# A change to a kernel

A Trainium2 kernel in raw Bass for eight cores. Each change is traced through the code before it is run; then its result is given, and at the end why.

## The inputs

From the reference program:

~~~python
kernel_name = 'mk_metaformer_d1_conv_nchw256_r2_6f81c8'
~~~

The reference program's inputs, by name, type and shape, before any split over the cores:

~~~text
x: float32 [4, 128, 32, 256]
L0_conv_Wq: float32 [256, 256]
L0_conv_bq: float32 [256]
L0_conv_Wk: float32 [256, 256]
L0_conv_W1: float32 [16, 128]
L0_conv_W2: float32 [128, 16]
L0_ffn_Wr: float32 [128, 8]
L0_ffn_br: float32 [8]
L0_ffn_W1: float32 [8, 128, 128]
L0_ffn_b1: float32 [8, 128]
L0_ffn_g1: float32 [8, 128]
L0_ffn_be1: float32 [8, 128]
L0_ffn_m1: float32 [8, 128]
L0_ffn_v1: float32 [8, 128]
L0_ffn_W2: float32 [8, 128, 128]
L0_ffn_b2: float32 [8, 128]
L0_ffn_g2: float32 [8, 128]
L0_ffn_be2: float32 [8, 128]
L0_ffn_m2: float32 [8, 128]
L0_ffn_v2: float32 [8, 128]
L0_ffn_Wo: float32 [8, 128, 128]
L0_ffn_bo: float32 [8, 128]
~~~

## The kernel

This version passes the check below. Parts that the changes do not touch are left out, as marked.

~~~python
from contextlib import ExitStack
import numpy as np
import concourse.bass as bass
from concourse import mybir
F32 = mybir.dt.float32
F32R = mybir.dt.float32r
ALU = mybir.AluOpType
ACT = mybir.ActivationFunctionType
AX_X = mybir.AxisListType.X
CORES = 8
P = 128
B, C, T, F = 4, 128, 32, 256
HEADS = 8
HD = F // HEADS
R = 16
E = 8
FH = F // P
TL = P // HD
TQ = T // TL
N = T * HD
BANK = 512
HALVES = N // BANK
PAIR = 2
CPB = TQ // PAIR
NCH = B * CPB
TPC = HEADS * PAIR
RING = 4
UNITS = B * E * HALVES
UPB = E * HALVES
WHOLE = UPB // 2
STORE = 32
OUT_SLOTS = 4
SPLIT_LAG = 6
LEAD = 5
LN_C_EPS = 1e-6
LN_T_EPS = 1e-5
BN_EPS = 1e-3
SCALE = float(HD) ** -0.5
LN_EXP_TABLES = "natural_log_exp_and_others"
CONST_COLS = (P, HD, P)
CONST_AT = np.cumsum((0,) + CONST_COLS).tolist()
STATS_PARTS = 4
VECTOR_STEPS = ("prm_var", "centre_weights", "stats", "var", "centre", "k_copy", "top", "gate_sum", "se_relu", "gate", "x1",
                "norm_t", "xn_low", "logits_add", "low1", "route_shift", "route_share")
POOL_STEPS = ("params", "fold", "low_weights", "pick", "xn_first")
SCALAR_STEPS = ("prm_root", "high_weights", "root", "q_copy", "exp", "se_exp", "attn_T_copy", "root_t", "x1_copy", "xn_rest",
                "xn_copy", "relu1", "relu2", "route_exp", "route_copy")
TENSOR_STEPS = ("prepare", "sum", "proj", "scores", "key_rows", "se1", "se2", "attn_T", "values", "x1_T", "xn_T", "logits",
                "layer1", "layer2", "route_T")
PLAN = {
# ... lines 51 to 107 left out
    "layer2": (31, 37, 44, 51, 55, 58, 62, 65, 67, 73, 77, 80, 85, 89, 92, 94, 98, 101, 104, 106, 108, 111, 115, 119,
        122, 124, 126, 130, 132, 135, 137, 138),
    "route_T": (129,),
}
def in_order(steps):
    return [(s, i) for _, s, i in sorted((place, s, i) for s in steps for i, place in enumerate(PLAN[s]) if place is not None)]
def rest_steps():
    steps, weighed, added, n = [], 0, 0, UNITS - STORE
    def add(upto, seconds):
        nonlocal weighed, added
        while added < min(upto, seconds if seconds == UNITS else seconds - SPLIT_LAG):
            while weighed < min(added + 1 + LEAD, seconds):
                steps.append(("weigh", weighed))
                weighed += 1
            steps.append((3, added))
            added += 1
    add(1, STORE)
    for i in range(n):
        u = STORE + i
        goal = 1 + (UNITS - 1) * (i + 1) // n
        if u + 1 < UNITS:
            steps.append((1, u + 1))
        add(added + (goal - added) // 2, u)
        steps.append((2, u))
        add(goal, u)
    add(UNITS, UNITS)
    return steps
REST = rest_steps()
def build_program(bacc):
    nc = bacc.Bacc("TRN2", target_bir_lowering=False, num_devices=CORES)
    def dram(name, shape, kind="ExternalInput"):
        return nc.dram_tensor(name, shape, F32, kind=kind)
    x_pos = dram("x_pos", [NCH, P, HEADS * C * PAIR]).ap()
    x_own_in = dram("x_own_in", [P, B, TQ, C]).ap()
# ... lines 142 to 156 left out
    with ctx:
        def sem(name):
            return ctx.enter_context(nc.semaphore(name))
        def scope():
            s = ExitStack()
            def sb(name, shape, dt=F32):
                return s.enter_context(nc.sbuf_tensor(name, shape, dt))
            return s, sb
        whole, sb = scope()
# ... lines 166 to 170 left out
        w_hi = [sb(f"w{n}_hi", [P, E, P], F32R) for n in range(2)]
        w_lo = [sb(f"w{n}_lo", [P, E, P], F32R) for n in range(2)]
# ... lines 173 to 177 left out
        b2_col = sb("b2_col", [P, E])
        bo = sb("bo_sb", [E, C])
        ps = ctx.enter_context(nc.psum_tensor("ps", [P, 8, BANK], F32))
        s_p, sb = scope()
# ... lines 182 to 187 left out
        s_h, sb = scope()
        ctx.enter_context(s_h)
        h2 = [sb(f"h2_{i}", [P, BANK]) for i in reversed(range(STORE))][::-1]
        s_a, sb = scope()
# ... lines 192 to 236 left out
        wr = sb("wr_sb", [C, E])
        wr_centred = sb("wr_centred", [C, E])
        s_a.close()
        s_d, sb = scope()
        h2_hi = sb("h2_hi", [P, OUT_SLOTS, BANK], F32R)
        h2_lo = sb("h2_lo", [P, OUT_SLOTS, BANK], F32R)
        wo_raw = sb("wo_raw", [P, E, P])
        w_hi.append(sb("wo_hi", [P, E, P], F32R))
        w_lo.append(sb("wo_lo", [P, E, P], F32R))
        route_T = sb("route_T", [E, N])
        w_buf = sb("w_buf", [P, E, N])
        bo_sum = sb("bo_sum", [C, N])
        s_d.close()
# ... lines 250 to 252 left out
        def bank1(u):
            return (1, 7)[u % 2]
        def bank2(u):
            return 2 if u < STORE or u % 2 == 0 else 0
        def before(bank, u):
            return max((v for v in range(u) if bank(v) == bank(u)), default=-1)
        def acc(b, j):
            return ps[:, 3 + 2 * (b % 2) + j]
        def tile(i):
            return tok_ps[:, i // 4, (i % 4) * C:(i % 4 + 1) * C]
        def logits_ps(b):
            bank = tok_ps[:, 0] if b < B - 1 else ps[:, 0]
            return bank[:, 0:TQ * E].rearrange("p (i e) -> p i e", e=E)
        def head(h):
            return att_ps[:, h // 4, (h % 4) * C:(h % 4 + 1) * C]
        def place(u):
            return u // UPB, u % UPB // HALVES, u % HALVES
        def columns(j):
            return slice(j * BANK, (j + 1) * BANK)
        def weighed_by_pool(u):
            return u % 2 == 1
        x_loaded = [sem(f"x_loaded{i}") for i in range(RING)]
        small_loaded = sem("small_loaded")
        consts_loaded = sem("consts_loaded")
        prm_loaded = sem("prm_loaded")
        w_loaded = [sem(f"w_loaded{n}") for n in range(3)]
        chan_loaded = [sem(f"chan_loaded{b}") for b in range(B)]
# ... lines 280 to 294 left out
        xm_ready = sem("xm_ready")
# ... lines 296 to 331 left out
        route_T_loaded = sem("route_T_loaded")
        route_loaded = [sem(f"route_loaded{e}") for e in range(E)]
# ... lines 334 to 343 left out
        w_lo_ready = sem("w_lo_ready")
        z1_full = sem("z1_full")
        h1_ready = sem("h1_ready")
        h1_hi_ready = sem("h1_hi_ready")
        h1_lo_ready = sem("h1_lo_ready")
        z2_full = sem("z2_full")
        h2_ready = sem("h2_ready")
        weighed_dve = sem("weighed_dve")
        weighed_pool = sem("weighed_pool")
        h2_hi_ready = sem("h2_hi_ready")
        h2_lo_ready = sem("h2_lo_ready")
        acc_added = sem("acc_added")
        bo_loaded = sem("bo_loaded")
        bo_sum_full = sem("bo_sum_full")
        bo_sum_ready = sem("bo_sum_ready")
        bo_added = sem("bo_added")
        out_ready = sem("out_ready")
        out_stored = sem("out_stored")
        K_FIRST = HEADS // FH // 2
        Q_COPIES = FH + HEADS // FH - K_FIRST
        XN_FIRST = TQ // 2
        SMALL = 6
        W1, W2, WO = range(3)
        BO_AT = 10
        def chunk_view(k):
            return ring[:, k % RING].rearrange("p (h c j) -> p h c j", h=HEADS, j=PAIR)
        def wait(eng, signal, value):
            if value > 0:
                eng.wait_ge(signal, value)
        def newton_step(eng, link, v, y, t, out_, signal):
            link(eng.tensor_tensor(t, v, y, ALU.mult))
            link(eng.tensor_tensor(t, t, y, ALU.mult))
            link(eng.tensor_scalar(t, t, -0.5, 1.5, ALU.mult, ALU.add))
            eng.tensor_tensor(out_, y, t, ALU.mult).then_inc(signal, 1)
        def wait_read1(eng, u):
            if 0 <= u < WHOLE:
                eng.wait_ge(h1_ready, u + 1)
            elif u >= WHOLE:
                eng.wait_ge(h1_lo_ready, u - WHOLE + 1)
        def weighed(u):
            return (weighed_pool, u // 2 + 1) if weighed_by_pool(u) else (weighed_dve, u // 2 + 1)
        def weigh(eng, u, signal):
            b, e, j = place(u)
            eng.wait_ge(route_loaded[e], 16)
            eng.wait_ge(h2_ready, u + 1)
            eng.tensor_tensor(h2[u % STORE][:], h2[u % STORE][:], w_buf[:, e, columns(j)], ALU.mult).then_inc(signal, 1)
        with nc.Block() as block:
            @block.sync
            def _(sp):
                def load_chunk(k):
                    if k >= RING:
                        sp.wait_ge(chunk_used, k - RING + 1)
                    sp.dma_start(ring[:, k % RING], x_pos[k]).then_inc(x_loaded[k % RING], 16)
                def load_own(b):
                    wait(sp, x1_pos_ready, HALVES * (b - 1))
                    sp.dma_start(x_own[:, b % 2], x_own_in[:, b]).then_inc(own_loaded[b], 16)
                    sp.dma_start(x1[:, b], x_chan[:, b]).then_inc(chan_loaded[b], 16)
                load_chunk(0)
                sp.dma_start(consts[:], consts_in).then_inc(consts_loaded, 16)
                load_chunk(1)
                sp.dma_start(prm[:, 0:5], prm_in).then_inc(prm_loaded, 16)
                load_chunk(2)
                load_chunk(3)
                sp.dma_start(wqk[:], wqk_in).then_inc(small_loaded, 16)
                sp.dma_start(bq_col[:], bq_in).then_inc(small_loaded, 16)
                sp.dma_start(se1_T[:], se1_in).then_inc(small_loaded, 16)
                sp.dma_start(se2_T[:], se2_in).then_inc(small_loaded, 16)
                sp.dma_start(br_bc[:], br_in.to_broadcast([P, E])).then_inc(small_loaded, 16)
                sp.dma_start(wr[:], wr_in).then_inc(small_loaded, 16)
                sp.dma_start(w_raw[W1][:], w_ins[W1]).then_inc(w_loaded[W1], 16)
                load_own(0)
                for k in range(RING, NCH):
                    load_chunk(k)
                    if k == 4:
                        sp.dma_start(w_raw[W2][:], w_ins[W2]).then_inc(w_loaded[W2], 16)
                    if k == 5:
                        sp.wait_ge(prm_ready, 1)
                        sp.dma_start(bn_rows[0:2].rearrange("n (e u) -> (n e) u", e=E), prm[:, 5]).then_inc(bn_stored, 16)
                        sp.dma_start(bn_rows[2].rearrange("(e u) -> e u", e=E), prm[0:E, 7]).then_inc(bn_stored, 16)
                    if k == 6:
                        sp.wait_ge(bn_stored, 32)
                        for i, row in enumerate((0, 2, 1)):
                            sp.dma_start(bn_bc[:, i].rearrange("p e u -> p (e u)"),
                                         bn_rows[row].unsqueeze(0).to_broadcast([P, E * P])).then_inc(bn_bc_loaded[i], 16)
                    if k == 9:
                        load_own(1)
                    if k == 14:
                        load_own(2)
                load_own(3)
                sp.wait_ge(chunk_used, NCH)
                sp.dma_start(wo_raw[:], w_ins[WO]).then_inc(w_loaded[WO], 16)
                sp.dma_start(bo[:], bo_in).then_inc(bo_loaded, 16)
                sp.wait_ge(route_T_copied, 1)
                sp.dma_start(route_rows.rearrange("e (i p) -> i e p", p=P),
                             route_rows_sb[:]).then_inc(route_stored, 16)
                sp.wait_ge(route_stored, 16)
                sp.dma_start(w_buf[:, 0], route_rows[0].unsqueeze(0).to_broadcast([P, N])).then_inc(route_loaded[0], 16)
                sp.dma_start(route_T[:], route_rows[:]).then_inc(route_T_loaded, 16)
                for e in range(1, E):
                    sp.dma_start(w_buf[:, e], route_rows[e].unsqueeze(0).to_broadcast([P, N])).then_inc(route_loaded[e], 16)
                for b in range(B):
                    for j in range(HALVES):
                        sp.wait_ge(out_ready, HALVES * b + j + 1)
                        sp.dma_start(out[:, b, columns(j)], x1[:, b, columns(j)]).then_inc(out_stored, 16)
                sp.wait_ge(out_stored, 16 * HALVES * B)
            @block.gpsimd
            def _(pool):
                chained = [0]
                def link(op):
                    chained[0] += 1
                    op.then_inc(pool_chain, 1)
                    pool.wait_ge(pool_chain, chained[0])
                def picks(k):
                    b, q = divmod(k, CPB)
                    own = rstd[:, b, q].rearrange("p h j -> p (h j)")
                    pool.wait_ge(guess_ready, k + 1)
                    newton_step(pool, link, var[:, k % 2], guess[:, k % 2], newton[:], own, rstd_ready)
                    pool.wait_ge(rstd_ready, k + 1)
                    wait(pool, chunk_used, k - 1)
                    pool.tensor_tensor(pick[:, k % 2].rearrange("p h j f -> p (h j) f"),
                                       own.unsqueeze(2).to_broadcast([P, TPC, HD]),
                                       column_of.unsqueeze(1).to_broadcast([P, TPC, HD]), ALU.mult).then_inc(pick_ready, 1)
                b_, g_, m_, v_, be_, scale_, shift_, tmp_ = (prm[:, i] for i in range(8))
                def fold_params():
                    pool.wait_ge(prm_guess, 1)
                    newton_step(pool, link, v_, scale_, tmp_, shift_, prm_rstd)
                    pool.wait_ge(prm_rstd, 1)
                    link(pool.tensor_tensor(b_, b_, m_, ALU.subtract))
                    link(pool.tensor_tensor(scale_, shift_, g_, ALU.mult))
                    link(pool.tensor_tensor(b_, b_, scale_, ALU.mult))
                    link(pool.tensor_tensor(shift_, b_, be_, ALU.add))
                    pool.tensor_scalar(tmp_, shift_, 1.0 / C, None, ALU.mult).then_inc(prm_ready, 1)
                def fold_weights(step):
                    n, op = ((W1, ALU.mult), (W1, ALU.add), (W2, ALU.mult))[step]
                    pool.wait_ge(bn_bc_loaded[step], 16)
                    if step == 0:
                        pool.wait_ge(w1_centred, 2)
                    if step == 1:
                        pool.wait_ge(bn_bc_used, 1)
                    if step == 2:
                        pool.wait_ge(w_loaded[W2], 16)
                    pool.tensor_tensor(w_raw[n][:], w_raw[n][:], bn_bc[:, step], op).then_inc(bn_bc_used, 1)
                def low_weights(n):
                    raw = wo_raw if n == WO else w_raw[n]
                    pool.wait_ge(w_hi_ready, n + 1)
                    pool.tensor_tensor(w_lo[n][:], raw[:], w_hi[n][:].bitcast(F32), ALU.subtract).then_inc(w_lo_ready, 1)
# ... lines 490 to 497 left out
                for s, b in in_order(POOL_STEPS):
# ... lines 499 to 506 left out
                    if s == "xn_first":
                        pool.wait_ge(norm_t_ready, b + 1)
                        wait(pool, xn_T_full, HALVES * b)
                        for i in range(XN_FIRST):
                            op = pool.tensor_scalar(xn_pos[:, i], x1_pos[:, i], rstd_t[:, i:i + 1], shift_t[:, i:i + 1],
                                                   ALU.mult, ALU.add)
                        op.then_inc(xn_first_ready, 1)
                def add_bo(b):
                    if b == 0:
                        for j in range(HALVES):
                            pool.wait_ge(bo_sum_ready, j + 1)
                    pool.tensor_tensor(x1[:, b], x1[:, b], bo_sum[:], ALU.add).then_inc(bo_added, 1)
                for layer, u in REST:
                    if layer == "weigh":
                        if weighed_by_pool(u):
                            weigh(pool, u, weighed_pool)
                        if u % UPB == BO_AT:
                            add_bo(u // UPB)
            @block.tensor
            def _(pe):
                def sum_tile(i):
                    k, j = divmod(i, PAIR)
                    b, q = divmod(k, CPB)
                    pe.wait_ge(pick_ready, k + 1)
                    if q == 0 and j == 0:
                        pe.wait_ge(zeroed, 1)
                        wait(pe, xm_ready, b)
                        pe.matmul(ps[:, 0, 0:FH * C], zeros[:], consts[:, 0:FH * C], start=True, stop=False)
                    for h in range(HEADS):
                        quad = (h % 4) * HD
                        mm = pe.matmul(ws_ps[quad:quad + HD, h // 4], pick[:, k % 2, h, j], chunk_view(k)[:, h, :, j],
                                       start=False, stop=(q == CPB - 1 and j == PAIR - 1 and h >= HEADS - 4))
                    if j == PAIR - 1:
                        mm.then_inc(chunk_used, 1)
                def prepare():
                    pe.wait_ge(w_loaded[W1], 16)
                    pe.wait_ge(small_loaded, 16 * SMALL)
                    for j in range(2):
                        pe.matmul(ps[:, bank1(j)], centre, w_raw[W1][:].rearrange("p e u -> p (e u)")[:, columns(j)],
                                  start=True, stop=True)
                    pe.matmul(ps[:, 2, 0:E], centre, wr[:], start=True, stop=True).then_inc(means_full, 1)
                    pe.wait_ge(prm_ready, 1)
                    pe.transpose(ps[:, 2, E:3 * E], prm[:, 6], ident[0:2 * E, 0:2 * E]).then_inc(prm_T_full, 1)
                def layer1(u):
                    b, e, j = place(u)
                    z = ps[:, bank1(u)]
                    if u == 0:
                        pe.wait_ge(w_hi_ready, 1)
                        pe.wait_ge(w_lo_ready, 1)
                        pe.wait_ge(small_ready, 2)
                    wait_read1(pe, before(bank1, u))
                    pe.wait_ge(xn_lo_ready, HALVES * (b + 1))
                    pe.matmul(z, w_hi[W1][:, e], xn_hi[b][:, columns(j)], start=True, stop=False)
                    pe.matmul(z, w_lo[W1][:, e], xn_hi[b][:, columns(j)], start=False, stop=False)
                    pe.matmul(z, w_hi[W1][:, e], xn_lo[b][:, columns(j)], start=False, stop=True).then_inc(z1_full, 1)
                def layer2(u):
                    b, e, j = place(u)
                    z = ps[:, bank2(u)]
                    if u == 0:
                        pe.wait_ge(bn_bc_used, 3)
                        pe.wait_ge(small_ready, 2)
                    wait(pe, h2_ready, before(bank2, u) + 1)
                    if before(bank2, u) < 0:
                        wait(pe, xm_ready, B if u else 0)
                    if u < WHOLE:
                        pe.wait_ge(h1_ready, u + 1)
                        pe.matmul(z, w_raw[W2][:, e], h1[:, u % 2], start=True, stop=True).then_inc(z2_full, 1)
                    else:
                        if u == WHOLE:
                            pe.wait_ge(w_hi_ready, 2)
                            pe.wait_ge(w_lo_ready, 2)
                        pe.wait_ge(h1_hi_ready, u - WHOLE + 1)
                        pe.matmul(z, w_hi[W2][:, e], h1_hi[:, u % 2], start=True, stop=False)
                        pe.matmul(z, w_lo[W2][:, e], h1_hi[:, u % 2], start=False, stop=False)
                        pe.wait_ge(h1_lo_ready, u - WHOLE + 1)
                        pe.matmul(z, w_hi[W2][:, e], h1_lo[:, u % 2], start=False, stop=True).then_inc(z2_full, 1)
                def layer3(u):
                    b, e, j = place(u)
                    if u == 0:
                        pe.wait_ge(w_lo_ready, 3)
                        pe.wait_ge(route_T_loaded, 16)
                        pe.wait_ge(bo_loaded, 16)
                        for i in range(HALVES):
                            pe.matmul(acc(1, i), bo[:], route_T[:, columns(i)], start=True, stop=True).then_inc(bo_sum_full, 1)
                    if e == 0:
                        wait(pe, out_ready, HALVES * (b - 2) + j + 1)
                    if u == UPB:
                        pe.wait_ge(bo_sum_ready, HALVES)
                    pe.wait_ge(h2_hi_ready, u + 1)
                    pe.matmul(acc(b, j), w_hi[WO][:, e], h2_hi[:, u % OUT_SLOTS], start=(e == 0), stop=False)
                    pe.matmul(acc(b, j), w_lo[WO][:, e], h2_hi[:, u % OUT_SLOTS], start=False, stop=False)
                    pe.wait_ge(h2_lo_ready, u + 1)
                    pe.matmul(acc(b, j), w_hi[WO][:, e], h2_lo[:, u % OUT_SLOTS], start=False,
                              stop=(e == E - 1)).then_inc(acc_added, 1)
                layers = {1: layer1, 2: layer2, 3: layer3}
                pe.wait_ge(consts_loaded, 16)
                for s, b in in_order(TENSOR_STEPS):
                    if s == "sum":
                        sum_tile(b)
                    if s == "prepare":
                        prepare()
# ... lines 608 to 615 left out
                    if s == "proj":
                        pe.wait_ge(xm_ready, b + 1)
                        if b == 0:
                            pe.wait_ge(small_loaded, 16 * SMALL)
                        wait(pe, attn_T_ready, b)
                        for i in range(2):
                            for m in range(FH):
# ... lines 623 to 663 left out
                    if s == "xn_T":
                        for j, signal in enumerate((xn_first_ready, xn_rest_ready)):
                            pe.wait_ge(signal, b + 1)
                            pe.wait_ge(x1_ready, HALVES * b + j + 1)
                            for i in range(j * TQ // 2, (j + 1) * TQ // 2):
                                mm = pe.transpose(tile(i), xn_pos[:, i], ident)
                            mm.then_inc(xn_T_full, 1)
                    if s == "logits":
                        pe.wait_ge(x1_ready, HALVES * (b + 1))
                        if b == B - 1:
                            pe.wait_ge(xm_ready, B)
                        else:
                            pe.wait_ge(xn_lo_ready, HALVES * (b + 1))
                        for i in range(TQ):
                            mm = pe.matmul(logits_ps(b)[:, i], x1[:, b, i * P:(i + 1) * P], wr_centred[:],
                                           start=True, stop=True)
                        mm.then_inc(logits_full, 1)
                for layer, u in REST:
                    if layer != "weigh":
                        layers[layer](u)
            @block.scalar
            def _(act):
                chained = [0]
                def root(v, out_, signal):
                    chained[0] += 1
                    act.activation(out_, v, ACT.Ln).then_inc(act_chain, 1)
                    act.wait_ge(act_chain, chained[0])
                    act.activation(out_, out_, ACT.Exp, scale=-0.5).then_inc(signal, 1)
                def high_weights(n):
                    if n == W1:
                        act.wait_ge(bn_bc_used, 2)
                    if n == W2:
                        act.wait_ge(bn_bc_used, 3)
                    if n == WO:
                        act.wait_ge(w_loaded[WO], 16)
                    raw = wo_raw if n == WO else w_raw[n]
                    act.activation(w_hi[n][:], raw[:], ACT.Copy).then_inc(w_hi_ready, 1)
                def relu1(u):
                    z = ps[:, bank1(u)]
                    act.wait_ge(z1_full, u + 1)
                    wait(act, z2_full, u - 1)
                    if u < WHOLE:
                        act.activation(h1[:, u % 2], z, ACT.Relu).then_inc(h1_ready, 1)
                    else:
                        act.activation(h1_hi[:, u % 2], z, ACT.Relu).then_inc(h1_hi_ready, 1)
                def relu2(u):
                    b, e, j = place(u)
                    wait(act, h2_lo_ready, u - STORE + 1)
                    act.wait_ge(z2_full, u + 1)
                    act.activation(h2[u % STORE][:], ps[:, bank2(u)], ACT.Relu, bias=b2_col[:, e:e + 1]).then_inc(h2_ready, 1)
                def high2(u):
                    act.wait_ge(*weighed(u))
                    wait(act, acc_added, u - OUT_SLOTS + 1)
                    act.activation(h2_hi[:, u % OUT_SLOTS], h2[u % STORE][:], ACT.Copy).then_inc(h2_hi_ready, 1)
                def copy_bo_sum():
                    for j in range(HALVES):
                        act.wait_ge(bo_sum_full, j + 1)
                        act.activation(bo_sum[:, columns(j)], acc(1, j), ACT.Copy).then_inc(bo_sum_ready, 1)
                layers = {1: relu1, 2: relu2}
                act.preload_act_table_set(LN_EXP_TABLES)
                for s, b in in_order(SCALAR_STEPS):
                    if s == "root":
                        act.wait_ge(var_ready, b + 1)
                        wait(act, rstd_ready, b - 1)
                        root(var[:, b % 2], guess[:, b % 2], guess_ready)
                    if s == "prm_root":
# ... lines 730 to 767 left out
                    if s == "attn_T_copy":
                        act.wait_ge(attn_T_full, b + 1)
                        wait(act, values_full, HALVES * b)
                        act.activation(attn_T[:], att_ps[:, 1, 0:C], ACT.Copy).then_inc(attn_T_ready, 1)
                    if s == "x1_copy":
                        for j in range(HALVES):
                            act.wait_ge(x1_T_full, HALVES * b + j + 1)
                            act.activation(x1[:, b, columns(j)], tok_ps[:, j], ACT.Copy).then_inc(x1_ready, 1)
                    if s == "root_t":
                        act.wait_ge(var_t_ready, b + 1)
                        root(var_t[:], guess_t[:], guess_t_ready)
                    if s == "xn_rest":
                        act.wait_ge(norm_t_ready, b + 1)
                        wait(act, xn_T_full, HALVES * b)
                        for i in range(XN_FIRST, TQ):
                            op = act.activation(xn_pos[:, i], x1_pos[:, i], ACT.Identity, scale=rstd_t[:, i:i + 1],
                                                bias=shift_t[:, i:i + 1])
                        op.then_inc(xn_rest_ready, 1)
                    if s == "xn_copy":
                        for j in range(HALVES):
                            act.wait_ge(xn_T_full, HALVES * b + j + 1)
                            act.activation(xn_hi[b][:, columns(j)], tok_ps[:, j], ACT.Copy).then_inc(xn_hi_ready, 1)
                for layer, u in REST:
                    if layer in layers:
                        layers[layer](u)
                    if layer == "weigh":
                        if u >= 1:
                            high2(u - 1)
                        if u == LEAD + 1:
                            copy_bo_sum()
                high2(UNITS - 1)
            @block.vector
            def _(dve):
                chained = [0]
                def link(op):
                    chained[0] += 1
                    op.then_inc(dve_chain, 1)
                    dve.wait_ge(dve_chain, chained[0])
                def low1(u):
                    if u >= WHOLE:
                        dve.wait_ge(h1_hi_ready, u - WHOLE + 1)
                        dve.scalar_tensor_tensor(h1_lo[:, u % 2], ps[:, bank1(u)], 0.0, h1_hi[:, u % 2].bitcast(F32), ALU.max,
                                                 ALU.subtract).then_inc(h1_lo_ready, 1)
                def low2(u):
                    dve.wait_ge(h2_hi_ready, u + 1)
                    dve.tensor_tensor(h2_lo[:, u % OUT_SLOTS], h2[u % STORE][:], h2_hi[:, u % OUT_SLOTS].bitcast(F32),
                                      ALU.subtract).then_inc(h2_lo_ready, 1)
                pair = "p (i j) -> p i j"
                def add_experts(b):
                    dve.wait_ge(bo_added, b + 1)
                    for j in range(HALVES):
                        dve.wait_ge(acc_added, UPB * (b + 1) - HALVES + j + 1)
                        dve.tensor_tensor(x1[:, b, columns(j)], acc(b, j), x1[:, b, columns(j)], ALU.add).then_inc(out_ready, 1)
                for s, b in in_order(VECTOR_STEPS):
                    if s == "prm_var":
                        dve.wait_ge(prm_loaded, 16)
                        dve.tensor_scalar(prm[:, 3], prm[:, 3], BN_EPS, None, ALU.add).then_inc(prm_var, 1)
                    if s == "stats":
                        k, part = divmod(b, STATS_PARTS)
                        if part == 0:
                            dve.wait_ge(x_loaded[k % RING], 16 * (k // RING + 1))
                            wait(dve, var_ready, k - 1)
                        for h in range(part * HEADS // STATS_PARTS, (part + 1) * HEADS // STATS_PARTS):
                            op = dve.bn_stats(bn6[:, k % 2, h], chunk_view(k)[:, h].rearrange("p c j -> p (c j)"))
                        if part == STATS_PARTS - 1:
                            op.then_inc(bn_done, 1)
                    if s == "var":
                        dve.wait_ge(bn_done, b + 1)
                        wait(dve, rstd_ready, b - 1)
                        dve.tensor_scalar(var[:, b % 2].rearrange("p (h j) -> p h j", j=PAIR), bn6[:, b % 2, :, 2:6:3],
                                          1.0 / C, LN_C_EPS, ALU.mult, ALU.add).then_inc(var_ready, 1)
                    if s == "low1":
                        low1(b)
# ... lines 841 to 925 left out
                    if s == "norm_t":
# ... lines 927 to 929 left out
                        link(dve.tensor_tensor(shift_t[:].rearrange(pair, j=2), bn6_t[:, :, 1:6:3],
                                               rstd_t[:].rearrange(pair, j=2), ALU.mult))
                        dve.tensor_scalar(shift_t[:], shift_t[:], -1.0, 1.0, ALU.mult, ALU.add).then_inc(norm_t_ready, 1)
                    if s == "xn_low":
                        for j in range(HALVES):
                            dve.wait_ge(xn_hi_ready, HALVES * b + j + 1)
                            dve.tensor_tensor(xn_lo[b][:, columns(j)], tok_ps[:, j], xn_hi[b][:, columns(j)].bitcast(F32),
                                              ALU.subtract).then_inc(xn_lo_ready, 1)
                    if s == "logits_add":
                        dve.wait_ge(logits_full, b + 1)
                        dve.wait_ge(norm_t_ready, b + 1)
                        dst = logits_b if b else logits
                        op = dve.tensor_tensor(dst[:], logits_ps(b),
                                               rstd_t[:].unsqueeze(2).to_broadcast([P, TQ, E]), ALU.mult)
                        if b:
                            link(op)
                            op = dve.tensor_tensor(logits[:], logits[:], logits_b[:], ALU.add)
                        op.then_inc(logits_added, 1)
                for layer, u in REST:
                    if layer == 1:
                        low1(u)
                    if layer == "weigh":
                        if not weighed_by_pool(u):
                            weigh(dve, u, weighed_dve)
                        if u >= 2:
                            low2(u - 2)
                        if u >= UPB and u % UPB == LEAD + 2:
                            add_experts(u // UPB - 1)
                low2(UNITS - 2)
                low2(UNITS - 1)
                add_experts(B - 1)
    return nc
def kernel(**inputs):
    import concourse.bacc as _bacc
    from concourse.bass_utils import run_bass_kernel_spmd as _run
    a = {n: np.asarray(v) for n, v in inputs.items()}
    x = a["x"]
    def tidy(v):
        return np.ascontiguousarray(v)
    consts = tidy(np.concatenate([np.eye(P, dtype=np.float32), np.tile(np.eye(HD, dtype=np.float32), (TL, 1)),
                                  np.full((P, P), 1 / C, np.float32)], 1))
    shared = {
        "consts": consts,
        "se1_T": tidy(a["L0_conv_W1"].T), "se2_T": tidy(a["L0_conv_W2"].T),
        "wr": a["L0_ffn_Wr"], "br": a["L0_ffn_br"].reshape(1, E), "bo": a["L0_ffn_bo"],
        "bn_params": tidy(np.concatenate([np.stack([a[f"L0_ffn_{p}{n}"] for p in ("b", "g", "m", "v", "be")], 1)
                                          for n in (1, 2)], 0)),
        "w1": tidy(a["L0_ffn_W1"].transpose(1, 0, 2)), "w2": tidy(a["L0_ffn_W2"].transpose(1, 0, 2)),
        "wo": tidy(a["L0_ffn_Wo"].transpose(1, 0, 2)),
    }
    in_maps = []
    for core in range(CORES):
        own = np.roll(np.arange(F), -core * HD)
        xr = x[:, :, :, own]
        pos = xr.reshape(B, C, CPB, PAIR, TL, HEADS, HD).transpose(0, 2, 4, 6, 5, 1, 3).reshape(NCH, P, HEADS * C * PAIR)
        wqk = np.stack([a[n][own][:, own].T.reshape(FH, P, F).transpose(1, 0, 2) for n in ("L0_conv_Wq", "L0_conv_Wk")], 1)
        in_maps.append({**shared, "x_pos": tidy(pos),
                        "x_own_in": tidy(xr[:, :, :, 0:HD].reshape(B, C, TQ, P).transpose(3, 0, 2, 1)),
                        "x_chan": tidy(xr[:, :, :, 0:HD].transpose(1, 0, 2, 3).reshape(C, B, N)),
                        "wqk_T": tidy(wqk), "bq_cols": tidy(a["L0_conv_bq"][own].reshape(FH, P).T)})
    r = _run(build_program(_bacc), in_maps, core_ids=list(range(CORES)))
    out = np.empty((B, C, T, F), np.float32)
    for core in range(CORES):
        out[:, :, :, core * HD:(core + 1) * HD] = r.results[core]["out"].reshape(C, B, T, HD).transpose(1, 0, 2, 3)
    return out
~~~

## The check

Each version is built for the chip and then run in the instruction-level simulator with its race detector on. The run must end, and the outputs must be finite and agree with the reference within bounds. A version can fail by a data race, a semaphore race, a deadlock, NaN or inf, wrong values, a read of memory that it has not written, or a refusal by the build. The simulator fills memory that was never written with NaN and refuses most reads of bytes that still belong to an earlier tile. The race detector takes semaphore waits and drains, with what follows from them, as order. Queue order serves between TensorE's matmuls and transposes, except in the row-tile case below; on another engine it does not order a compute instruction's write after an earlier compute instruction's read, whatever the distance. It also counts as data races, when nothing orders them, two engines on one PSUM bank and 32-partition quadrant, reads included; two matmuls from different row tiles of one tiling mode into one bank and quadrant; and two Pool instructions in which different Q7 cores both read or both write the same 16 partitions, the cores being counted from each operand's start partition. A wait on an engine's compute instruction covers its earlier compute instructions. Most reads of SBUF or PSUM bytes last written under another tensor's name are refused, padding included.

## Change 1, to the kernel above

~~~diff
--- before.py
+++ after.py
@@ -30,12 +30,14 @@
 WHOLE = UPB // 2
 STORE = 32
 OUT_SLOTS = 4
-SPLIT_LAG = 6
 LEAD = 5
+ROUNDS = UNITS - STORE
+EARLY_ROUNDS = 28
 LN_C_EPS = 1e-6
 LN_T_EPS = 1e-5
 BN_EPS = 1e-3
 SCALE = float(HD) ** -0.5
+ADD_ORDER = (0, 2, 1, 3)
 LN_EXP_TABLES = "natural_log_exp_and_others"
 CONST_COLS = (P, HD, P)
 CONST_AT = np.cumsum((0,) + CONST_COLS).tolist()
@@ -111,28 +113,10 @@
 }
 def in_order(steps):
     return [(s, i) for _, s, i in sorted((place, s, i) for s in steps for i, place in enumerate(PLAN[s]) if place is not None)]
-def rest_steps():
-    steps, weighed, added, n = [], 0, 0, UNITS - STORE
-    def add(upto, seconds):
-        nonlocal weighed, added
-        while added < min(upto, seconds if seconds == UNITS else seconds - SPLIT_LAG):
-            while weighed < min(added + 1 + LEAD, seconds):
-                steps.append(("weigh", weighed))
-                weighed += 1
-            steps.append((3, added))
-            added += 1
-    add(1, STORE)
-    for i in range(n):
-        u = STORE + i
-        goal = 1 + (UNITS - 1) * (i + 1) // n
-        if u + 1 < UNITS:
-            steps.append((1, u + 1))
-        add(added + (goal - added) // 2, u)
-        steps.append((2, u))
-        add(goal, u)
-    add(UNITS, UNITS)
-    return steps
-REST = rest_steps()
+def stored_split(a):
+    return False
+def stored_by(i):
+    return min(STORE, (STORE * max(0, i) + EARLY_ROUNDS - 1) // EARLY_ROUNDS)
 def build_program(bacc):
     nc = bacc.Bacc("TRN2", target_bir_lowering=False, num_devices=CORES)
     def dram(name, shape, kind="ExternalInput"):
@@ -240,6 +224,8 @@
         s_d, sb = scope()
         h2_hi = sb("h2_hi", [P, OUT_SLOTS, BANK], F32R)
         h2_lo = sb("h2_lo", [P, OUT_SLOTS, BANK], F32R)
+        stored_hi = sb("stored_hi", [P, 2, BANK], F32R)
+        stored_lo = sb("stored_lo", [P, 2, BANK], F32R)
         wo_raw = sb("wo_raw", [P, E, P])
         w_hi.append(sb("wo_hi", [P, E, P], F32R))
         w_lo.append(sb("wo_lo", [P, E, P], F32R))
@@ -257,7 +243,7 @@
         def before(bank, u):
             return max((v for v in range(u) if bank(v) == bank(u)), default=-1)
         def acc(b, j):
-            return ps[:, 3 + 2 * (b % 2) + j]
+            return ps[:, (3 if b < STORE // UPB else 5) + j]
         def tile(i):
             return tok_ps[:, i // 4, (i % 4) * C:(i % 4 + 1) * C]
         def logits_ps(b):
@@ -269,8 +255,6 @@
             return u // UPB, u % UPB // HALVES, u % HALVES
         def columns(j):
             return slice(j * BANK, (j + 1) * BANK)
-        def weighed_by_pool(u):
-            return u % 2 == 1
         x_loaded = [sem(f"x_loaded{i}") for i in range(RING)]
         small_loaded = sem("small_loaded")
         consts_loaded = sem("consts_loaded")
@@ -348,11 +332,14 @@
         h1_lo_ready = sem("h1_lo_ready")
         z2_full = sem("z2_full")
         h2_ready = sem("h2_ready")
-        weighed_dve = sem("weighed_dve")
-        weighed_pool = sem("weighed_pool")
+        stored_weighed = sem("stored_weighed")
+        stored_hi_ready = sem("stored_hi_ready")
+        stored_lo_ready = sem("stored_lo_ready")
+        stored_added = sem("stored_added")
+        fresh_weighed = sem("fresh_weighed")
         h2_hi_ready = sem("h2_hi_ready")
         h2_lo_ready = sem("h2_lo_ready")
-        acc_added = sem("acc_added")
+        fresh_added = sem("fresh_added")
         bo_loaded = sem("bo_loaded")
         bo_sum_full = sem("bo_sum_full")
         bo_sum_ready = sem("bo_sum_ready")
@@ -380,13 +367,8 @@
                 eng.wait_ge(h1_ready, u + 1)
             elif u >= WHOLE:
                 eng.wait_ge(h1_lo_ready, u - WHOLE + 1)
-        def weighed(u):
-            return (weighed_pool, u // 2 + 1) if weighed_by_pool(u) else (weighed_dve, u // 2 + 1)
-        def weigh(eng, u, signal):
-            b, e, j = place(u)
-            eng.wait_ge(route_loaded[e], 16)
-            eng.wait_ge(h2_ready, u + 1)
-            eng.tensor_tensor(h2[u % STORE][:], h2[u % STORE][:], w_buf[:, e, columns(j)], ALU.mult).then_inc(signal, 1)
+        def split_upto(a):
+            return sum(stored_split(v) for v in range(a))
         with nc.Block() as block:
             @block.sync
             def _(sp):
@@ -441,9 +423,9 @@
                 sp.dma_start(route_T[:], route_rows[:]).then_inc(route_T_loaded, 16)
                 for e in range(1, E):
                     sp.dma_start(w_buf[:, e], route_rows[e].unsqueeze(0).to_broadcast([P, N])).then_inc(route_loaded[e], 16)
-                for b in range(B):
+                for n, b in enumerate(ADD_ORDER):
                     for j in range(HALVES):
-                        sp.wait_ge(out_ready, HALVES * b + j + 1)
+                        sp.wait_ge(out_ready, HALVES * n + j + 1)
                         sp.dma_start(out[:, b, columns(j)], x1[:, b, columns(j)]).then_inc(out_stored, 16)
                 sp.wait_ge(out_stored, 16 * HALVES * B)
             @block.gpsimd
@@ -512,16 +494,17 @@
                                                    ALU.mult, ALU.add)
                         op.then_inc(xn_first_ready, 1)
                 def add_bo(b):
-                    if b == 0:
+                    if b == ADD_ORDER[0]:
                         for j in range(HALVES):
                             pool.wait_ge(bo_sum_ready, j + 1)
                     pool.tensor_tensor(x1[:, b], x1[:, b], bo_sum[:], ALU.add).then_inc(bo_added, 1)
-                for layer, u in REST:
-                    if layer == "weigh":
-                        if weighed_by_pool(u):
-                            weigh(pool, u, weighed_pool)
-                        if u % UPB == BO_AT:
-                            add_bo(u // UPB)
+                for u in range(STORE):
+                    b, e, j = place(u)
+                    pool.wait_ge(route_loaded[e], 16)
+                    pool.wait_ge(h2_ready, u + 1)
+                    pool.tensor_tensor(h2[u][:], h2[u][:], w_buf[:, e, columns(j)], ALU.mult).then_inc(stored_weighed, 1)
+                    if u % (UPB // 2) == BO_AT // 2:
+                        add_bo(ADD_ORDER[u // (UPB // 2)])
             @block.tensor
             def _(pe):
                 def sum_tile(i):
@@ -565,9 +548,13 @@
                     if u == 0:
                         pe.wait_ge(bn_bc_used, 3)
                         pe.wait_ge(small_ready, 2)
-                    wait(pe, h2_ready, before(bank2, u) + 1)
-                    if before(bank2, u) < 0:
-                        wait(pe, xm_ready, B if u else 0)
+                    last = before(bank2, u)
+                    if last >= STORE:
+                        pe.wait_ge(h2_lo_ready, last - STORE + 1)
+                    elif last >= 0:
+                        pe.wait_ge(h2_ready, last + 1)
+                    elif u:
+                        pe.wait_ge(xm_ready, B)
                     if u < WHOLE:
                         pe.wait_ge(h1_ready, u + 1)
                         pe.matmul(z, w_raw[W2][:, e], h1[:, u % 2], start=True, stop=True).then_inc(z2_full, 1)
@@ -580,25 +567,40 @@
                         pe.matmul(z, w_lo[W2][:, e], h1_hi[:, u % 2], start=False, stop=False)
                         pe.wait_ge(h1_lo_ready, u - WHOLE + 1)
                         pe.matmul(z, w_hi[W2][:, e], h1_lo[:, u % 2], start=False, stop=True).then_inc(z2_full, 1)
+                def first_of_layer3():
+                    pe.wait_ge(w_lo_ready, 3)
+                    pe.wait_ge(route_T_loaded, 16)
+                    pe.wait_ge(bo_loaded, 16)
+                    for i in range(HALVES):
+                        pe.matmul(acc(B - 1, i), bo[:], route_T[:, columns(i)], start=True, stop=True).then_inc(bo_sum_full, 1)
+                def layer3_stored(a):
+                    b, e, j = place(a)
+                    if e == 0 and b == 1:
+                        pe.wait_ge(out_ready, j + 1)
+                    z = acc(b, j)
+                    if stored_split(a):
+                        n = split_upto(a)
+                        pe.wait_ge(stored_hi_ready, n + 1)
+                        pe.matmul(z, w_hi[WO][:, e], stored_hi[:, n % 2], start=(e == 0), stop=False)
+                        pe.matmul(z, w_lo[WO][:, e], stored_hi[:, n % 2], start=False, stop=False)
+                        pe.wait_ge(stored_lo_ready, n + 1)
+                        pe.matmul(z, w_hi[WO][:, e], stored_lo[:, n % 2], start=False, stop=(e == E - 1)).then_inc(stored_added, 1)
+                    else:
+                        pe.wait_ge(stored_weighed, a + 1)
+                        pe.matmul(z, wo_raw[:, e], h2[a][:], start=(e == 0), stop=(e == E - 1)).then_inc(stored_added, 1)
                 def layer3(u):
                     b, e, j = place(u)
-                    if u == 0:
-                        pe.wait_ge(w_lo_ready, 3)
-                        pe.wait_ge(route_T_loaded, 16)
-                        pe.wait_ge(bo_loaded, 16)
-                        for i in range(HALVES):
-                            pe.matmul(acc(1, i), bo[:], route_T[:, columns(i)], start=True, stop=True).then_inc(bo_sum_full, 1)
-                    if e == 0:
-                        wait(pe, out_ready, HALVES * (b - 2) + j + 1)
-                    if u == UPB:
+                    n = u - STORE
+                    if u == STORE:
                         pe.wait_ge(bo_sum_ready, HALVES)
-                    pe.wait_ge(h2_hi_ready, u + 1)
-                    pe.matmul(acc(b, j), w_hi[WO][:, e], h2_hi[:, u % OUT_SLOTS], start=(e == 0), stop=False)
-                    pe.matmul(acc(b, j), w_lo[WO][:, e], h2_hi[:, u % OUT_SLOTS], start=False, stop=False)
-                    pe.wait_ge(h2_lo_ready, u + 1)
-                    pe.matmul(acc(b, j), w_hi[WO][:, e], h2_lo[:, u % OUT_SLOTS], start=False,
-                              stop=(e == E - 1)).then_inc(acc_added, 1)
-                layers = {1: layer1, 2: layer2, 3: layer3}
+                    if e == 0 and b == B - 1:
+                        pe.wait_ge(out_ready, HALVES + j + 1)
+                    z = acc(b, j)
+                    pe.wait_ge(h2_hi_ready, n + 1)
+                    pe.matmul(z, w_hi[WO][:, e], h2_hi[:, n % OUT_SLOTS], start=(e == 0), stop=False)
+                    pe.matmul(z, w_lo[WO][:, e], h2_hi[:, n % OUT_SLOTS], start=False, stop=False)
+                    pe.wait_ge(h2_lo_ready, n + 1)
+                    pe.matmul(z, w_hi[WO][:, e], h2_lo[:, n % OUT_SLOTS], start=False, stop=(e == E - 1)).then_inc(fresh_added, 1)
                 pe.wait_ge(consts_loaded, 16)
                 for s, b in in_order(TENSOR_STEPS):
                     if s == "sum":
@@ -678,9 +680,17 @@
                             mm = pe.matmul(logits_ps(b)[:, i], x1[:, b, i * P:(i + 1) * P], wr_centred[:],
                                            start=True, stop=True)
                         mm.then_inc(logits_full, 1)
-                for layer, u in REST:
-                    if layer != "weigh":
-                        layers[layer](u)
+                for i in range(ROUNDS + 2):
+                    if i < ROUNDS:
+                        layer2(STORE + i)
+                    if i + 1 < ROUNDS:
+                        layer1(STORE + i + 1)
+                    if i == 0:
+                        first_of_layer3()
+                    for a in range(stored_by(i - 1), stored_by(i)):
+                        layer3_stored(a)
+                    if 1 <= i <= ROUNDS:
+                        layer3(STORE + i - 1)
             @block.scalar
             def _(act):
                 chained = [0]
@@ -708,18 +718,23 @@
                         act.activation(h1_hi[:, u % 2], z, ACT.Relu).then_inc(h1_hi_ready, 1)
                 def relu2(u):
                     b, e, j = place(u)
-                    wait(act, h2_lo_ready, u - STORE + 1)
                     act.wait_ge(z2_full, u + 1)
-                    act.activation(h2[u % STORE][:], ps[:, bank2(u)], ACT.Relu, bias=b2_col[:, e:e + 1]).then_inc(h2_ready, 1)
+                    act.activation(h2[u][:], ps[:, bank2(u)], ACT.Relu, bias=b2_col[:, e:e + 1]).then_inc(h2_ready, 1)
                 def high2(u):
-                    act.wait_ge(*weighed(u))
-                    wait(act, acc_added, u - OUT_SLOTS + 1)
-                    act.activation(h2_hi[:, u % OUT_SLOTS], h2[u % STORE][:], ACT.Copy).then_inc(h2_hi_ready, 1)
+                    n = u - STORE
+                    act.wait_ge(fresh_weighed, n + 1)
+                    wait(act, fresh_added, n - OUT_SLOTS + 1)
+                    act.activation(h2_hi[:, n % OUT_SLOTS], ps[:, bank2(u)], ACT.Relu).then_inc(h2_hi_ready, 1)
+                def high_stored(a):
+                    n = split_upto(a)
+                    act.wait_ge(stored_weighed, a + 1)
+                    if n >= 2:
+                        act.wait_ge(stored_added, max(v for v in range(a) if split_upto(v) == n - 2 and stored_split(v)) + 1)
+                    act.activation(stored_hi[:, n % 2], h2[a][:], ACT.Copy).then_inc(stored_hi_ready, 1)
                 def copy_bo_sum():
                     for j in range(HALVES):
                         act.wait_ge(bo_sum_full, j + 1)
-                        act.activation(bo_sum[:, columns(j)], acc(1, j), ACT.Copy).then_inc(bo_sum_ready, 1)
-                layers = {1: relu1, 2: relu2}
+                        act.activation(bo_sum[:, columns(j)], acc(B - 1, j), ACT.Copy).then_inc(bo_sum_ready, 1)
                 act.preload_act_table_set(LN_EXP_TABLES)
                 for s, b in in_order(SCALAR_STEPS):
                     if s == "root":
@@ -787,15 +802,15 @@
                         for j in range(HALVES):
                             act.wait_ge(xn_T_full, HALVES * b + j + 1)
                             act.activation(xn_hi[b][:, columns(j)], tok_ps[:, j], ACT.Copy).then_inc(xn_hi_ready, 1)
-                for layer, u in REST:
-                    if layer in layers:
-                        layers[layer](u)
-                    if layer == "weigh":
-                        if u >= 1:
-                            high2(u - 1)
-                        if u == LEAD + 1:
-                            copy_bo_sum()
-                high2(UNITS - 1)
+                for i in range(ROUNDS):
+                    if i + 1 < ROUNDS:
+                        relu1(STORE + i + 1)
+                    if i == 0:
+                        copy_bo_sum()
+                    for a in range(stored_by(i - 1), stored_by(i)):
+                        if stored_split(a):
+                            high_stored(a)
+                    high2(STORE + i)
             @block.vector
             def _(dve):
                 chained = [0]
@@ -808,15 +823,31 @@
                         dve.wait_ge(h1_hi_ready, u - WHOLE + 1)
                         dve.scalar_tensor_tensor(h1_lo[:, u % 2], ps[:, bank1(u)], 0.0, h1_hi[:, u % 2].bitcast(F32), ALU.max,
                                                  ALU.subtract).then_inc(h1_lo_ready, 1)
+                def weigh(u):
+                    b, e, j = place(u)
+                    dve.wait_ge(route_loaded[e], 16)
+                    dve.wait_ge(z2_full, u + 1)
+                    dve.scalar_tensor_tensor(ps[:, bank2(u)], ps[:, bank2(u)], b2_col[:, e:e + 1], w_buf[:, e, columns(j)],
+                                             ALU.add, ALU.mult).then_inc(fresh_weighed, 1)
                 def low2(u):
-                    dve.wait_ge(h2_hi_ready, u + 1)
-                    dve.tensor_tensor(h2_lo[:, u % OUT_SLOTS], h2[u % STORE][:], h2_hi[:, u % OUT_SLOTS].bitcast(F32),
-                                      ALU.subtract).then_inc(h2_lo_ready, 1)
+                    n = u - STORE
+                    dve.wait_ge(h2_hi_ready, n + 1)
+                    dve.scalar_tensor_tensor(h2_lo[:, n % OUT_SLOTS], ps[:, bank2(u)], 0.0, h2_hi[:, n % OUT_SLOTS].bitcast(F32),
+                                             ALU.max, ALU.subtract).then_inc(h2_lo_ready, 1)
+                def low_stored(a):
+                    n = split_upto(a)
+                    dve.wait_ge(stored_hi_ready, n + 1)
+                    dve.tensor_tensor(stored_lo[:, n % 2], h2[a][:], stored_hi[:, n % 2].bitcast(F32),
+                                      ALU.subtract).then_inc(stored_lo_ready, 1)
                 pair = "p (i j) -> p i j"
                 def add_experts(b):
-                    dve.wait_ge(bo_added, b + 1)
+                    dve.wait_ge(bo_added, ADD_ORDER.index(b) + 1)
                     for j in range(HALVES):
-                        dve.wait_ge(acc_added, UPB * (b + 1) - HALVES + j + 1)
+                        done = UPB * (b + 1) - HALVES + j + 1
+                        if b < STORE // UPB:
+                            dve.wait_ge(stored_added, done)
+                        else:
+                            dve.wait_ge(fresh_added, done - STORE)
                         dve.tensor_tensor(x1[:, b, columns(j)], acc(b, j), x1[:, b, columns(j)], ALU.add).then_inc(out_ready, 1)
                 for s, b in in_order(VECTOR_STEPS):
                     if s == "prm_var":
@@ -945,19 +976,20 @@
                             link(op)
                             op = dve.tensor_tensor(logits[:], logits[:], logits_b[:], ALU.add)
                         op.then_inc(logits_added, 1)
-                for layer, u in REST:
-                    if layer == 1:
-                        low1(u)
-                    if layer == "weigh":
-                        if not weighed_by_pool(u):
-                            weigh(dve, u, weighed_dve)
-                        if u >= 2:
-                            low2(u - 2)
-                        if u >= UPB and u % UPB == LEAD + 2:
-                            add_experts(u // UPB - 1)
-                low2(UNITS - 2)
-                low2(UNITS - 1)
-                add_experts(B - 1)
+                for i in range(ROUNDS):
+                    weigh(STORE + i)
+                    if i + 1 < ROUNDS:
+                        low1(STORE + i + 1)
+                    for a in range(stored_by(i - 1), stored_by(i)):
+                        if stored_split(a):
+                            low_stored(a)
+                        if a == UPB + 2:
+                            add_experts(0)
+                    if i == UPB + 1:
+                        add_experts(2)
+                    low2(STORE + i)
+                add_experts(1)
+                add_experts(3)
     return nc
 def kernel(**inputs):
     import concourse.bacc as _bacc
~~~

### Trace

1. Hunks in order.
 - Constants: SPLIT_LAG goes; ROUNDS = 32, EARLY_ROUNDS = 28 and ADD_ORDER = (0, 2, 1, 3) arrive.
 - `rest_steps`/`REST` go; `stored_split` (always False) and `stored_by` arrive.
 - SBUF: `stored_hi`, `stored_lo`, each [P, 2, 512] F32R, in scope s_d.
 - `acc`: banks 3, 4 for b = 0, 1; banks 5, 6 for b = 2, 3.
 - Semaphores: `weighed_dve`, `weighed_pool`, `acc_added` go; `stored_weighed`, `stored_hi_ready`, `stored_lo_ready`, `stored_added`, `fresh_weighed`, `fresh_added` arrive.
 - SP: output stores follow ADD_ORDER.
 - Pool: weighs h2[0..31] and calls `add_bo`.
 - PE: new bank wait in `layer2`; `first_of_layer3`, `layer3_stored`, `layer3`; a rounds loop.
 - ACT: `high2` reads PSUM; `high_stored`; a rounds loop.
 - DVE: `weigh` in place in PSUM, `low2` from PSUM, `low_stored`, `add_experts`, a rounds loop.

2. Sizes. N = 32*32 = 1024, HALVES = 2, UPB = 16, UNITS = 64, WHOLE = 8. Units 0..31 (batches 0, 1) are stored; 32..63 (batches 2, 3) are fresh.

3. Space. The new tensors add 2*2*2048 = 8192 bytes per partition to s_d and shift wo_raw and everything after it. s_d now holds 8+8+4+4+4+4+4+4+32+4 = 76 KiB. What s_a puts under the moved tensors is in lines left out, so no total or overlap can be formed. `stored_split` is False, so the two new tensors are never accessed.

4. Operand legality. `weigh` has one tensor from PSUM, w_buf from SBUF, a [P,1] scalar b2_col, and fp32 output in PSUM: one PSUM tensor input, as the Trainium skill's PSUM page requires of VectorE. `low2` likewise has one PSUM input. ACT reading PSUM is allowed. `pe.matmul(z, wo_raw[:, e], h2[a][:], ...)` is fp32 by fp32, 512 columns, one bank. All are legal.

5. Values. Fresh: (z + b2)*w, then Relu. Does this equal Relu(z + b2)*w? It does for w >= 0; the weights come from exp and a share in the steps `route_exp` and `route_share`, whose bodies are left out, and nothing printed suggests a negative weight. `low2` recomputes max(ps, 0) minus the high part, which matches `high2`.

6. Banks of layer 2. For u = 32, bank 2, last = 31: wait h2_ready 32. For u = 33, bank 0, last = -1: wait xm_ready B. Bank 0 also held the logits of b = 3. Is that read ordered before? `first_of_layer3` runs in PE round 0 after layer2(32) and layer1(33), and waits `route_T_loaded`, which follows the routing result. layer2(33) is in round 1, after it. For u = 34, last = 32: h2_lo_ready 1, given after DVE low2(32), which itself follows ACT through h2_hi_ready. The bank is free by then. Within a unit the chain is z2_full, fresh_weighed, h2_hi_ready, h2_lo_ready, so DVE and ACT never meet on the bank.

7. Slots. high2 with n = 4 waits fresh_added 1, so layer3 n = 0 has read slot 0; n = 31 waits fresh_added 28. low2 follows high2. The slots are protected.

8. bo_sum. PE writes banks 5, 6 in round 0; ACT `copy_bo_sum` in its round 0 waits bo_sum_full; PE layer3(32) waits bo_sum_ready 2 before starting bank 5. Pool u = 5 runs add_bo(0) after bo_sum_ready; u = 13, 21, 29 run add_bo(2), (1), (3). `add_experts` waits index+1: 1, 2, 3, 4 for the order 0, 2, 1, 3. The counts agree.

9. Rounds, first trips. stored_by(i) = (32i + 27)//28, with 0 for i <= 0. Round 0: none. Round 1: 59//28 = 2, so a = 0, 1. PE round 1: layer2(33), layer1(34), stored 0, 1, then layer3(32). layer3(32) needs h2_hi_ready 1 and h2_lo_ready 1, from ACT and DVE round 0. ACT round 0: relu1(33), copy_bo_sum, high2(32). DVE round 0: weigh(32), low1(33), low2(32). None of these needs PE round 1 beyond round 0 work, so it proceeds.

10. Middle trip: where batch 1 takes over banks 3, 4. `layer3_stored(16)`: place gives b = 1, e = 0, j = 0, so it executes `pe.wait_ge(out_ready, j + 1)`, value 1. Who supplies the first out_ready? Only `add_experts`. On DVE the first call is `if a == UPB + 2: add_experts(0)`, a = 18; `add_experts(2)` comes at i = 17.
 - stored_by(14) = 475//28 = 16.
 - stored_by(15) = 507//28 = 18.
 - stored_by(16) = 539//28 = 19.
 So a = 16, 17 fall in round 15, and a = 18 falls in round 16.

11. Can DVE reach a = 18 while PE stands in round 15 at a = 16? DVE round 15 finishes: weigh(47) needs layer2(47), issued at the head of PE round 15; low1(48) needs relu1(48), fed by layer1(48), also before the stored part; low2(47) needs high2(47), which waits fresh_added 12, met by PE round 12. DVE round 16 begins with `weigh(STORE + i)` = weigh(48), which executes `dve.wait_ge(z2_full, u + 1)`, value 49. The 49th z2_full comes from layer2(48), the first call of PE round 16.

12. PE cannot get there: its queue stands on out_ready 1 inside round 15. DVE cannot pass z2_full 49, so it never runs add_experts(0). Does another path raise either semaphore? z2_full is raised only in `layer2`, out_ready only in `add_experts`. No. ACT then stops in round 16 at relu1(49), for want of z1_full 50, and SP stops on out_ready 1. The cycle is closed by program order and needs no particular timing.

13. Remaining places. For batch 3, layer3(48) is in PE round 17, waits out_ready 3 and uses bank 5, which also carries batch 2. add_experts(2) is at DVE i = 17, after weigh(49) and low1(50), both fed by the head of PE round 17. It waits fresh_added 15 and 16, that is layer3(46) and layer3(47), done in PE rounds 15 and 16. This handover would work, which shows by contrast that only the stored one is a round late.

14. Weighing. The wait cycle of steps 10 to 12 occurs on every schedule. The moved layout of step 3 could hide an overlap, but no printed line shows one. The forecast is that the run stops with PE on out_ready and DVE on z2_full.

Verdict before the run: it deadlocks (chance of passing: 3 in 100).

### Result

The version deadlocked.

~~~text
DeadlockException: Deadlock detected!
simulate(): machine quiescent with 7 timeline(s) still parked — deadlock:
  Core 0: DVE waits for PE, PE waits for DVE.
  Core 0: DVE is stuck at I-3327 (TensorScalarPtr, kernel.py:830): z2_full (Sem195) is 48 and must be >= 49. PE I-1726 (Matmult, kernel.py:569) would add 1, but comes 10 instructions after I-1711, where PE is stuck; 15 more instructions would add to it.
  Core 0: PE is stuck at I-1711 (EventSemaphore, just before kernel.py:590): out_ready (Sem209) is 0 and must be >= 1. DVE I-3332 (TensorTensor, kernel.py:851) would add 1, but comes 3 instructions after I-3327, where DVE is stuck; 7 more instructions would add to it.
  Core 0: SP is stuck at I-123 (DMACopy, kernel.py:429): out_ready (Sem209) is 0 and must be >= 1. DVE I-3332 (TensorTensor, kernel.py:851) would add 1, but comes 3 instructions after I-3327, where DVE is stuck; 7 more instructions would add to it.
  Core 0: ACT is stuck at I-2519 (EventSemaphore, just before kernel.py:718): z1_full (Sem191) is 49 and must be >= 50. PE I-1731 (Matmult, kernel.py:544) would add 1, but comes 14 instructions after I-1711, where PE is stuck; 14 more instructions would add to it.
  Core 0: PL is stuck at I-3469 (EventSemaphore, just after kernel.py:505): barrier_Pool_Activation_PE_DVE_SP_gather (Sem96) is 0 and must be >= 4. ACT I-3460 (Drain, just after kernel.py:727) would add 1, but comes 63 instructions after I-2519, where ACT is stuck; 3 more instructions would add to it.
~~~

## Trying a fix

Steps 10 to 12 found this cycle. PE stands on out_ready 1 before kernel.py:590 (a = 16, round 15); DVE stands on z2_full 49 at kernel.py:830, round 16's weigh(48). Hanging add_experts(0) on a = UPB puts it in the round whose PE step waits.

~~~diff
--- before.py
+++ after.py
@@ -984,5 +984,5 @@
                         if stored_split(a):
                             low_stored(a)
-                        if a == UPB + 2:
+                        if a == UPB:
                             add_experts(0)
                     if i == UPB + 1:
~~~

In DVE round 15, add_experts(0) now follows weigh(47) and low1(48). It needs stored_added 15 and 16, given by PE in rounds 13 and 14, and bo_added 1, so out_ready 1 and 2 free a = 16 and 17. The order 0, 2, 1, 3 stays, as do all counts. The remaining risk is a fault hidden behind the stop, likely from the shifted layout or the in-place PSUM weighing; the first 15 rounds already exercised both. Chance of passing: 88 in 100.

The patched version passed the check.

The run confirms that the handover of banks 3 and 4 was the only fault the check found; the patched version was not run on a chip. The patch cures it without extra waits: `add_experts(0)` moves from a = 18 to a = 16. It gives up only the two stored units of slack that the late call left for `stored_added`. The forecast's guess of a fault hidden by the layout did not come true in the check.

## Why change 1 failed

The deciding rule is in the code: each engine meets its own waits in program order, so a wait is met only if the instruction that raises its semaphore has nothing ahead of it that needs a later instruction of the waiting engine.

Before the change, the banks alternated with the batch, and for this last part Pool, TensorE, ScalarE and VectorE followed one list, REST. `add_experts(0)` stood at the weighing of unit 23, and TensorE's first wait for it stood at `layer3(32)`, later in that list. Giving batches 0 and 1 the same banks moved the wait to the first unit of batch 1.

A chip would hang too: the debugging page of the Trainium skill names unsatisfiable semaphore waits as a cause of hangs. Not run on a chip.

The trace in hindsight. The forecast was right. Steps 10 to 12 decided it, and they hold. Step 13's contrast holds on recount: `add_experts(2)` in round 17 needs fresh_added 15 and 16, from rounds 15 and 16, and the patched version leaves that call where it was and passes. Step 3 (overlap with s_a), step 5 (no negative routing weight) and step 6 (logits of bank 0 already read) leaned on left-out lines. The patched version keeps the layout, the relu order and the bank waits and passes the check, which settles those doubts for the simulator only.

To carry over. When a PSUM accumulator is reused in a schedule unrolled by rounds on several engines, compute the round in which the matmul waits for the bank and the round in which the evacuating engine frees it, and check that nothing ahead of the evacuation on that engine needs, directly or through another engine, a TensorE instruction that stands after that wait, whether in the same round or a later one.
